# A change to a kernel

A Trainium2 kernel in raw Bass. Each change is traced through the code before it is run; then its result is given, and at the end why.

## The inputs

From the reference program:

~~~python
kernel_name = 'mk_cond_resid_d1_seqx_r4_8652c8'
_drawn_inputs = setup_inputs
def setup_inputs(seed: int=0):
    np.random.seed(seed)
    _w = jnp.asarray
    def _rec_inputs():
        import jax
        import jax.numpy as jnp
        _rk = jax.random.key(seed)
        x = 0.0001044 + 1 * jax.random.normal(jax.random.fold_in(_rk, 1), (32, 256, 256), jnp.float32)
        _lenS = 256 - jax.random.randint(jax.random.fold_in(_rk, 7), (32,), 0, max(1, 256 // 4) + 1, jnp.int32)
        _lenS2 = 256 - jax.random.randint(jax.random.fold_in(_rk, 8), (32,), 0, max(1, 256 // 4) + 1, jnp.int32)
        cond_1024 = 0.00141218 + 0.997886 * jax.random.normal(jax.random.fold_in(_rk, 11), (32, 256), jnp.float32)
        return (x, cond_1024)
    x, cond_1024 = _rec_inputs()
    def _L0_cond_setup():
        import jax, jax.numpy as jnp
        import numpy as np
        B, T, C = (64, 128, 256)
        key = jax.random.key(seed)
        ks = jax.random.split(key, 17)
        s_in = 1.0 / np.sqrt(C)
        def lin(kw, kb, fan_in):
            s = 1.0 / np.sqrt(fan_in)
            W = jax.random.uniform(kw, (C, fan_in), jnp.float32, -s, s)
            b = jax.random.uniform(kb, (C,), jnp.float32, -s, s)
            return (W, b)
        Wxz, bxz = lin(ks[0], ks[1], C)
        Whz, bhz = lin(ks[2], ks[3], C)
        Wxr, bxr = lin(ks[4], ks[5], C)
        Whr, bhr = lin(ks[6], ks[7], C)
        Wxh, bxh = lin(ks[8], ks[9], C)
        Whh, bhh = lin(ks[10], ks[11], C)
        Whq, bhq = lin(ks[12], ks[13], C)
        X = jax.random.normal(ks[14], (B, T, C), jnp.float32)
        h0 = jax.random.normal(ks[15], (B, C), jnp.float32)
        return {'X': X, 'h0': h0, 'Wxz': Wxz, 'bxz': bxz, 'Whz': Whz, 'bhz': bhz, 'Wxr': Wxr, 'bxr': bxr, 'Whr': Whr, 'bhr': bhr, 'Wxh': Wxh, 'bxh': bxh, 'Whh': Whh, 'bhh': bhh, 'Whq': Whq, 'bhq': bhq}
    _L0_cond_all = _L0_cond_setup()
    _L0_cond_in = {k: v for k, v in _L0_cond_all.items() if k in ('Wxz', 'bxz', 'Whz', 'bhz', 'Wxr', 'bxr', 'Whr', 'bhr', 'Wxh', 'bxh', 'Whh', 'bhh', 'Whq', 'bhq')}
    del _L0_cond_all
    return {'x': x, 'cond_1024': cond_1024, 'L0_cond_Wxz': _L0_cond_in['Wxz'], 'L0_cond_bxz': _L0_cond_in['bxz'], 'L0_cond_Whz': _L0_cond_in['Whz'], 'L0_cond_bhz': _L0_cond_in['bhz'], 'L0_cond_Wxr': _L0_cond_in['Wxr'], 'L0_cond_bxr': _L0_cond_in['bxr'], 'L0_cond_Whr': _L0_cond_in['Whr'], 'L0_cond_bhr': _L0_cond_in['bhr'], 'L0_cond_Wxh': _L0_cond_in['Wxh'], 'L0_cond_bxh': _L0_cond_in['bxh'], 'L0_cond_Whh': _L0_cond_in['Whh'], 'L0_cond_bhh': _L0_cond_in['bhh'], 'L0_cond_Whq': _L0_cond_in['Whq'], 'L0_cond_bhq': _L0_cond_in['bhq']}
def setup_inputs(seed=0):
    import zlib
    import numpy as np
    out = dict(_drawn_inputs(seed))
    spreads = {}
    factors = {'L0_cond_bxz': 21.65,
     'L0_cond_Whz': 3.845,
     'L0_cond_bhz': 23.279,
     'L0_cond_Wxr': 8.0,
     'L0_cond_bxr': 64.0,
     'L0_cond_Whr': 40.972,
     'L0_cond_bhr': 64.0,
     'L0_cond_bxh': 3.155,
     'L0_cond_bhh': 3.53}
    for name, (base, spread) in spreads.items():
        noise = np.random.default_rng([zlib.crc32(name.encode()), seed]).standard_normal(out[name].shape)
        drawn = base * np.exp(spread * noise) if base else spread * noise
        out[name] = jnp.asarray(drawn.astype(out[name].dtype))
    for name, factor in factors.items():
        out[name] = (out[name] * factor).astype(out[name].dtype)
    return out
~~~

## The kernel

This version passes the check below.

~~~python
import concourse.bass as bass
from concourse import mybir
from contextlib import ExitStack
B = 32
T = 256
C = 256
P = 128
K = C // P
NQ = P // B
CS = 2
NC = T // CS
W = CS * B
SLOTS = 2 * CS
NIT = NC // 2
PAD = 2
DMA = 16
R, N, Z = range(3)
ROUNDS = 24
WCOLS = 192
AHEAD = [((1, 0),)] + [((0, 0), (1, 0), (1, 1))] * (SLOTS - 1)
def gru_kernel(nc, xt, xr, h0t, wx, whz, whr, whh, whq, bxh, bq, out):
    fp32 = mybir.dt.float32
    bf16 = mybir.dt.bfloat16
    ALU = mybir.AluOpType
    ACT = mybir.ActivationFunctionType
    ctx = ExitStack()
    with ctx:
        def sb(name, shape, dt=fp32):
            return ctx.enter_context(nc.sbuf_tensor(name, shape, dt))
        def banks(name, n):
            return ctx.enter_context(nc.psum_tensor(name, [P, n, 512], fp32))
        def sem(name):
            return ctx.enter_context(nc.semaphore(name))
        wx_sb = sb("wx_sb", [P, 3, K, C])
        whz_sb = sb("whz_sb", [P, K, C])
        whr_sb = sb("whr_sb", [P, K, C])
        whh_sb = sb("whh_sb", [P, K, C])
        whq_sb = sb("whq_sb", [P, K, C])
        bxh_sb = sb("bxh_sb", [P, 2, K, 3])
        b_sb = sb("b_sb", [P, K, 3])
        bq_sb = sb("bq_sb", [P, P])
        ones_sb = sb("ones_sb", [P, WCOLS], bf16)
        act_warm = sb("act_warm", [1, 1])
        res_seen = sb("res_seen", [1, 1])
        xt_sb = sb("xt_sb", [P, 2, K, W])
        xres_sb = sb("xres_sb", [P, 2, P])
        o_sb = sb("o_sb", [P, 2, P])
        h_sb = sb("h_sb", [P, K, SLOTS, B])
        r_sb = sb("r_sb", [P, K, B])
        rh_sb = sb("rh_sb", [P, K, B])
        z_sb = sb("z_sb", [P, K, B])
        zh_sb = sb("zh_sb", [P, K, B])
        c_sb = sb("c_sb", [P, K, B])
        u_sb = sb("u_sb", [P, K, B])
        r_ps = banks("r_ps", K)
        c_ps = banks("c_ps", K)
        z_ps = [banks(f"z_ps{p}", 1) for p in range(2)]
        y_ps = [banks(f"y_ps{p}", 1) for p in range(2)]
        s_wx = [sem(f"s_wx{gate}") for gate in (R, N, Z)]
        s_whz = sem("s_whz")
        s_whr = sem("s_whr")
        s_whh = sem("s_whh")
        s_whq = sem("s_whq")
        s_b = sem("s_b")
        s_bq = sem("s_bq")
        s_init = sem("s_init")
        s_xt = [sem(f"s_xt{p}") for p in range(2)]
        s_rows = [sem(f"s_rows{p}") for p in range(2)]
        s_ones = sem("s_ones")
        s_warm = sem("s_warm")
        s_bias = sem("s_bias")
        s_seed0 = sem("s_seed0")
        s_seed_r = sem("s_seed_r")
        s_seed_c = sem("s_seed_c")
        s_seed_z = sem("s_seed_z")
        s_seed_y = sem("s_seed_y")
        s_xt_used = sem("s_xt_used")
        s_r_ps = [sem(f"s_r_ps{o}") for o in range(K)]
        s_z_ps = sem("s_z_ps")
        s_c_ps = [sem(f"s_c_ps{o}") for o in range(K)]
        s_y_ps = sem("s_y_ps")
        s_r = [sem(f"s_r{o}") for o in range(K)]
        s_z = sem("s_z")
        s_c = [sem(f"s_c{o}") for o in range(K)]
        s_rh = [sem(f"s_rh{k}") for k in range(K)]
        s_u = [sem(f"s_u{k}") for k in range(K)]
        s_h = [sem(f"s_h{k}") for k in range(K)]
        s_zh = sem("s_zh")
        s_res = sem("s_res")
        block = ctx.enter_context(nc.Block())
        @block.sync
        def _(sp):
            sp.dma_start(xt_sb[:, 0], xt[PAD]).then_inc(s_xt[0], DMA)
            for gate in (R, N, Z):
                sp.dma_start(wx_sb[:, gate], wx[gate]).then_inc(s_wx[gate], DMA)
            sp.dma_start(xt_sb[:, 1], xt[PAD + 1]).then_inc(s_xt[1], DMA)
            sp.dma_start(bq_sb[:], bq).then_inc(s_bq, DMA)
            sp.dma_start(whq_sb[:], whq).then_inc(s_whq, DMA)
            for p in range(2):
                sp.dma_start(xres_sb[:, p], xr[p]).then_inc(s_rows[p], DMA)
            with sp.Fori(0, NIT) as i:
                for p in range(2):
                    c = i * 2 + p
                    sp.wait_ge(s_xt_used, c + 1)
                    sp.dma_start(xt_sb[:, p], xt[c + 2 + PAD]).then_inc(s_xt[p], DMA)
                    sp.wait_ge(s_res, c * CS + 2 * CS)
                    sp.dma_start(out[c], o_sb[:, p]).then_inc(s_rows[p], DMA)
                    sp.dma_start(xres_sb[:, p], xr[c + PAD]).then_inc(s_rows[p], DMA)
            for p in range(2):
                sp.wait_ge(s_res, (NC + p + 2) * CS)
                sp.dma_start(out[NC + p], o_sb[:, p]).then_inc(s_rows[p], DMA)
            for p in range(2):
                sp.wait_ge(s_xt[p], DMA * (NIT + 1))
                sp.wait_ge(s_rows[p], DMA * 2 * (NIT + 1))
        @block.scalar
        def _(act):
            act.dma_start(bxh_sb[:], bxh).then_inc(s_b, DMA)
            act.dma_start(h_sb[:, :, SLOTS - 1], h0t).then_inc(s_init, DMA)
            act.dma_start(whr_sb[:], whr).then_inc(s_whr, DMA)
            act.dma_start(whz_sb[:], whz).then_inc(s_whz, DMA)
            act.dma_start(whh_sb[:], whh).then_inc(s_whh, DMA)
            act.wait_ge(s_ones, 1)
            nc.scalar.activation(act_warm[:], ones_sb[0:1, 0:1], ACT.Sigmoid)
            def seed(ps, gate):
                return nc.scalar.copy(ps, b_sb[:, :, gate:gate + 1].to_broadcast([P, K, W]))
            def z_view(p):
                return z_ps[p][:, 0, 0:K * W].rearrange("p (o c) -> p o c", o=K)
            def seed_y(p):
                return nc.scalar.copy(y_ps[p][:, 0, 0:P], bq_sb[:])
            act.wait_ge(s_bias, 1)
            act.wait_ge(s_warm, 1)
            seed(r_ps[:, :, 0:W], R).then_inc(s_seed0, 1)
            seed(c_ps[:, :, 0:W], N).then_inc(s_seed0, 1)
            seed(c_ps[:, :, W:2 * W], N).then_inc(s_seed_c, CS)
            seed(z_view(0), Z).then_inc(s_seed0, 1)
            seed(z_view(1), Z).then_inc(s_seed_z, CS)
            act.wait_ge(s_warm, 2)
            act.wait_ge(s_bq, DMA)
            act.wait_ge(s_whq, DMA)
            seed_y(1).then_inc(s_seed_y, CS)
            with act.Fori(0, NIT) as i:
                for u in range(SLOTS):
                    t = i * SLOTS + u
                    p, s = divmod(u, CS)
                    here = slice(B * u, B * u + B)
                    for o in range(K):
                        act.wait_ge(s_r_ps[o], t + 1)
                        nc.scalar.activation(r_sb[:, o], r_ps[:, o, here], ACT.Sigmoid).then_inc(s_r[o], 1)
                    if s == 0:
                        seed(r_ps[:, :, W * (1 - p):W * (1 - p) + W], R).then_inc(s_seed_r, CS)
                    act.wait_ge(s_z_ps, t + 1)
                    nc.scalar.activation(z_sb[:], z_view(p)[:, :, B * s:B * s + B], ACT.Sigmoid).then_inc(s_z, 1)
                    if s == CS - 1:
                        act.wait_ge(s_res, t + CS)
                        seed_y(p).then_inc(s_seed_y, CS)
                    for o in range(K):
                        act.wait_ge(s_c_ps[o], t + 1)
                        nc.scalar.activation(c_sb[:, o], c_ps[:, o, here], ACT.Tanh).then_inc(s_c[o], 1)
                    if s == CS - 1:
                        act.wait_ge(s_xt[p], (i + 2) * DMA)
                        for o in range(K):
                            act.wait_ge(s_c[o], t + 1)
                        seed(c_ps[:, :, W * p:W * p + W], N).then_inc(s_seed_c, CS)
                        seed(z_view(p), Z).then_inc(s_seed_z, CS)
        @block.vector
        def _(dve):
            nc.vector.memset(ones_sb[:], 1.0).then_inc(s_ones, 1)
            dve.wait_ge(s_b, DMA)
            nc.vector.tensor_tensor(b_sb[:], bxh_sb[:, 0], bxh_sb[:, 1], ALU.add).then_inc(s_bias, 1)
            dve.wait_ge(s_init, DMA)
            for k in range(K):
                nc.vector.memset(u_sb[:, k], 0.0).then_inc(s_u[k], 1)
                nc.vector.memset(h_sb[:, k, CS], 0.0).then_inc(s_h[k], 1)
            nc.vector.memset(res_seen[:], 0.0).then_inc(s_res, CS)
            def residual(p, chunk, row_dmas):
                dve.wait_ge(s_rows[p], row_dmas)
                dve.wait_ge(s_y_ps, chunk + PAD + 1)
                nc.vector.tensor_tensor(o_sb[:, p], y_ps[p][:, 0, 0:P], xres_sb[:, p], ALU.add).then_inc(s_res, CS)
            with dve.Fori(0, NIT) as i:
                for u in range(SLOTS):
                    t = i * SLOTS + u
                    p, s = divmod(u, CS)
                    old = h_sb[:, :, (u - 1) % SLOTS]
                    new = h_sb[:, :, u]
                    for k in range(K):
                        dve.wait_ge(s_r[k], t + 1)
                        if u > 0:
                            dve.wait_ge(s_h[k], t + 1)
                        nc.vector.tensor_tensor(rh_sb[:, k], r_sb[:, k], old[:, k], ALU.mult).then_inc(s_rh[k], 1)
                    dve.wait_ge(s_z, t + 1)
                    nc.vector.tensor_tensor(zh_sb[:], z_sb[:], old, ALU.mult).then_inc(s_zh, 1)
                    for k in range(K):
                        dve.wait_ge(s_c[k], t + 1)
                        nc.vector.scalar_tensor_tensor(u_sb[:, k], z_sb[:, k], 1.0, c_sb[:, k],
                                                       ALU.subtract, ALU.mult, reverse0=True).then_inc(s_u[k], 1)
                    dve.wait_ge(s_zh, t + 1)
                    for k in range(K):
                        dve.wait_ge(s_u[k], t + 2)
                        nc.vector.tensor_tensor(new[:, k], zh_sb[:, k], u_sb[:, k], ALU.add).then_inc(s_h[k], 1)
                    if s == 0:
                        residual(p, i * 2 + p - PAD, i * (2 * DMA) + DMA)
            for p in range(2):
                residual(p, NC + p - PAD, NIT * (2 * DMA) + DMA)
        @block.tensor
        def _(pe):
            def mm(ps, weights, moving, start=False, **kw):
                return nc.tensor.matmul(ps, weights, moving, start=start, stop=False, skip_group_check=True, **kw)
            def columns(ps, cols, w, k, o, moving, start=False):
                for j in range(NQ):
                    last = mm(ps[B * j:B * j + B, cols], w[:, k, P * o + B * j:P * o + B * j + B], moving,
                              start=start, tile_position=(0, B * j))
                return last
            def x_piece(p, gate, piece):
                o, k = divmod(piece, K)
                if gate == Z:
                    ps, cols = z_ps[p][:, 0], slice(W * o, W * o + W)
                else:
                    ps, cols = (r_ps if gate == R else c_ps)[:, o], slice(W * p, W * p + W)
                return columns(ps, cols, wx_sb[:, gate], k, o, xt_sb[:, p, k])
            def y_piece(p, k):
                for j in range(NQ):
                    half, step = divmod(j, CS)
                    last = mm(y_ps[p][B * j:B * j + B, 0, 0:P], h_sb[:, k, CS * p + step], whq_sb[:, k, P * half:P * half + P],
                              tile_position=(0, B * j))
                return last
            def r_part(u, k, o, moving):
                return columns(r_ps[:, o], slice(B * u, B * u + B), whr_sb, k, o, moving)
            warm_banks = [ps[:, o] for ps in (r_ps, c_ps) for o in range(K)]
            warm_banks += [ps[p][:, 0] for ps in (z_ps, y_ps) for p in range(2)]
            pe.wait_ge(s_ones, 1)
            for ps in warm_banks:
                warm = mm(ps[:, 0:P], ones_sb[:, 0:P], ones_sb[:, 0:P], start=True)
            warm.then_inc(s_warm, 1)
            spare = y_ps[1][:, 0, 2 * P:2 * P + WCOLS]
            for n in range(ROUNDS):
                for j in range(NQ):
                    warm = mm(spare[B * j:B * j + B], ones_sb[:, B * j:B * j + B], ones_sb[:], start=True,
                              tile_position=(0, B * j))
                if n == ROUNDS - 2:
                    warm.then_inc(s_y_ps, 1)
            warm.then_inc(s_warm, 1)
            pe.wait_ge(s_xt[0], DMA)
            for gate in (R, N, Z):
                pe.wait_ge(s_seed0, gate + 1)
                if gate == N:
                    pe.wait_ge(s_seed_c, CS)
                pe.wait_ge(s_wx[gate], DMA)
                for o in range(K):
                    for k in range(K):
                        ps = z_ps[0][:, 0, W * o:W * o + W] if gate == Z else (r_ps if gate == R else c_ps)[:, o, 0:W]
                        last = mm(ps, wx_sb[:, gate, k, P * o:P * o + P], xt_sb[:, 0, k])
            last.then_inc(s_xt_used, 1)
            pe.wait_ge(s_whr, DMA)
            pe.wait_ge(s_init, DMA)
            for k, o in AHEAD[0]:
                r_part(0, k, o, h_sb[:, k, SLOTS - 1])
            pe.wait_ge(s_whz, DMA)
            pe.wait_ge(s_whh, DMA)
            pe.wait_ge(s_xt[1], DMA)
            with pe.Fori(1, T + 1, SLOTS) as first:
                for u in range(SLOTS):
                    done = first + u if u else first
                    p, s = divmod(u, CS)
                    q = 1 - p
                    old = h_sb[:, :, (u - 1) % SLOTS]
                    pieces = (2 * s, 2 * s + 1)
                    if u == 0:
                        pe.wait_ge(s_u[1], done)
                        r_part(u, 1, 0, u_sb[:, 1])
                        pe.wait_ge(s_h[0], done)
                        r_part(u, 0, 0, old[:, 0]).then_inc(s_r_ps[0], 1)
                        r_part(u, 0, 1, old[:, 0])
                        pe.wait_ge(s_h[1], done)
                        r_part(u, 1, 1, old[:, 1]).then_inc(s_r_ps[1], 1)
                    else:
                        pe.wait_ge(s_u[0], done)
                        r_part(u, 0, 0, u_sb[:, 0])
                        pe.wait_ge(s_u[1], done)
                        r_part(u, 1, 0, u_sb[:, 1]).then_inc(s_r_ps[0], 1)
                        r_part(u, 1, 1, u_sb[:, 1])
                        pe.wait_ge(s_h[0], done)
                        r_part(u, 0, 1, old[:, 0]).then_inc(s_r_ps[1], 1)
                    if s == 0:
                        pe.wait_ge(s_seed_c, done)
                    x_piece(q, N, pieces[0])
                    if u > 0:
                        pe.wait_ge(s_h[1], done)
                    for o in range(K):
                        for k in range(K):
                            z_mm = columns(z_ps[p][:, 0], slice(W * o + B * s, W * o + B * s + B), whz_sb, k, o, old[:, k])
                    z_mm.then_inc(s_z_ps, 1)
                    x_piece(q, N, pieces[1])
                    if s == 0:
                        pe.wait_ge(s_seed_z, done)
                    x_piece(q, Z, pieces[0])
                    for k in range(K):
                        pe.wait_ge(s_rh[k], done)
                        for o in range(K):
                            c_mm = columns(c_ps[:, o], slice(B * u, B * u + B), whh_sb, k, o, rh_sb[:, k])
                            if k == K - 1:
                                c_mm.then_inc(s_c_ps[o], 1)
                    x_piece(q, Z, pieces[1])
                    if s == 0:
                        pe.wait_ge(s_seed_r, done)
                    for piece in pieces:
                        x_mm = x_piece(q, R, piece)
                    if s == CS - 1:
                        x_mm.then_inc(s_xt_used, 1)
                    pe.wait_ge(s_zh, done)
                    for k, o in AHEAD[(u + 1) % SLOTS]:
                        r_part((u + 1) % SLOTS, k, o, zh_sb[:, k])
                    if s == 0:
                        pe.wait_ge(s_seed_y, done)
                    y_mm = y_piece(q, s)
                    if s == CS - 1:
                        y_mm.then_inc(s_y_ps, 1)
            pe.wait_ge(s_seed_y, T + 1)
            for k in range(K):
                pe.wait_ge(s_h[k], T + 1)
            for k in range(K):
                y_mm = y_piece(1, k)
            y_mm.then_inc(s_y_ps, 1)
def kernel(x, cond_1024, L0_cond_Wxz, L0_cond_bxz, L0_cond_Whz, L0_cond_bhz, L0_cond_Wxr, L0_cond_bxr,
           L0_cond_Whr, L0_cond_bhr, L0_cond_Wxh, L0_cond_bxh, L0_cond_Whh, L0_cond_bhh, L0_cond_Whq,
           L0_cond_bhq):
    import numpy as np
    import concourse.bacc as bacc
    from concourse.bass_utils import run_bass_kernel_spmd
    def contraction_first(w):
        return np.asarray(w).T.reshape(K, P, C).transpose(1, 0, 2)
    x = np.asarray(x)
    def gate_biases(*b):
        return np.stack([np.asarray(v) for v in b]).reshape(3, K, P).transpose(2, 1, 0)
    chunks = x.transpose(2, 1, 0).reshape(K, P, NC, W).transpose(2, 1, 0, 3)
    rows = x.reshape(B, NC, CS, K, P).transpose(1, 3, 2, 0, 4).reshape(NC, P, P)
    arrays = {
        "xt": np.pad(chunks, ((PAD, PAD), (0, 0), (0, 0), (0, 0))),
        "xr": np.pad(rows, ((PAD, 0), (0, 0), (0, 0))),
        "h0t": np.asarray(cond_1024).T.reshape(K, P, B).transpose(1, 0, 2),
        "wx": np.stack([contraction_first(w) for w in (L0_cond_Wxr, L0_cond_Wxh, L0_cond_Wxz)]),
        "whz": contraction_first(L0_cond_Whz),
        "whr": contraction_first(L0_cond_Whr),
        "whh": contraction_first(L0_cond_Whh),
        "whq": contraction_first(L0_cond_Whq),
        "bxh": np.stack([gate_biases(L0_cond_bxr, L0_cond_bxh, L0_cond_bxz),
                         gate_biases(L0_cond_bhr, L0_cond_bhh, L0_cond_bhz)], axis=1),
        "bq": np.repeat(np.asarray(L0_cond_bhq).reshape(K, P), CS * B, axis=0),
    }
    nc = bacc.Bacc("TRN2", target_bir_lowering=False, num_devices=1)
    args, feed = [], {}
    for name, a in arrays.items():
        a = np.ascontiguousarray(a)
        feed[f"in_{name}_dram"] = a
        args.append(nc.dram_tensor(f"in_{name}_dram", a.shape, mybir.dt.from_np(a.dtype),
                                   kind="ExternalInput").ap())
    args.append(nc.dram_tensor("out_dram", (NC + PAD, P, P), mybir.dt.float32, kind="ExternalOutput").ap())
    gru_kernel(nc, *args)
    r = run_bass_kernel_spmd(nc, [feed], core_ids=[0])
    rows = r.results[0]["out_dram"][PAD:]
    return rows.reshape(NC, K, CS, B, P).transpose(3, 0, 2, 1, 4).reshape(B, T, C)
~~~

## The check

Each version is built for the chip and then run in the instruction-level simulator with its race detector on. The run must end, and the outputs must be finite and agree with the reference within bounds. A version can fail by a data race, a semaphore race, a deadlock, NaN or inf, wrong values, a read of memory that it has not written, or a refusal by the build. The simulator fills memory that was never written with NaN and refuses most reads of bytes that still belong to an earlier tile.

## Change 1, to the kernel above

~~~diff
--- before.py
+++ after.py
@@ -46,16 +46,17 @@
         xres_sb = sb("xres_sb", [P, 2, P])
         o_sb = sb("o_sb", [P, 2, P])
         h_sb = sb("h_sb", [P, K, SLOTS, B])
-        r_sb = sb("r_sb", [P, K, B])
         rh_sb = sb("rh_sb", [P, K, B])
         z_sb = sb("z_sb", [P, K, B])
         zh_sb = sb("zh_sb", [P, K, B])
-        c_sb = sb("c_sb", [P, K, B])
         u_sb = sb("u_sb", [P, K, B])
         r_ps = banks("r_ps", K)
         c_ps = banks("c_ps", K)
         z_ps = [banks(f"z_ps{p}", 1) for p in range(2)]
         y_ps = [banks(f"y_ps{p}", 1) for p in range(2)]
+        spare = slice(P, P + B)
+        r_out = [[y_ps[1 - p][:, 0, spare], y_ps[p][:, 0, spare]] for p in range(2)]
+        c_out = [[z_ps[p][:, 0, spare], y_ps[p][:, 0, P + B:P + 2 * B]] for p in range(2)]
         s_wx = [sem(f"s_wx{gate}") for gate in (R, N, Z)]
         s_whz = sem("s_whz")
         s_whr = sem("s_whr")
@@ -144,18 +145,20 @@
                     p, s = divmod(u, CS)
                     here = slice(B * u, B * u + B)
                     for o in range(K):
+                        if s == CS - 1 and o == K - 1:
+                            act.wait_ge(s_res, t + CS)
                         act.wait_ge(s_r_ps[o], t + 1)
-                        nc.scalar.activation(r_sb[:, o], r_ps[:, o, here], ACT.Sigmoid).then_inc(s_r[o], 1)
+                        nc.scalar.activation(r_out[p][o], r_ps[:, o, here], ACT.Sigmoid).then_inc(s_r[o], 1)
                     if s == 0:
                         seed(r_ps[:, :, W * (1 - p):W * (1 - p) + W], R).then_inc(s_seed_r, CS)
                     act.wait_ge(s_z_ps, t + 1)
                     nc.scalar.activation(z_sb[:], z_view(p)[:, :, B * s:B * s + B], ACT.Sigmoid).then_inc(s_z, 1)
                     if s == CS - 1:
-                        act.wait_ge(s_res, t + CS)
+                        act.wait_ge(s_rh[K - 1], t + 1)
                         seed_y(p).then_inc(s_seed_y, CS)
                     for o in range(K):
                         act.wait_ge(s_c_ps[o], t + 1)
-                        nc.scalar.activation(c_sb[:, o], c_ps[:, o, here], ACT.Tanh).then_inc(s_c[o], 1)
+                        nc.scalar.activation(c_out[p][o], c_ps[:, o, here], ACT.Tanh).then_inc(s_c[o], 1)
                     if s == CS - 1:
                         act.wait_ge(s_xt[p], (i + 2) * DMA)
                         for o in range(K):
@@ -186,12 +189,12 @@
                         dve.wait_ge(s_r[k], t + 1)
                         if u > 0:
                             dve.wait_ge(s_h[k], t + 1)
-                        nc.vector.tensor_tensor(rh_sb[:, k], r_sb[:, k], old[:, k], ALU.mult).then_inc(s_rh[k], 1)
+                        nc.vector.tensor_tensor(rh_sb[:, k], r_out[p][k], old[:, k], ALU.mult).then_inc(s_rh[k], 1)
                     dve.wait_ge(s_z, t + 1)
                     nc.vector.tensor_tensor(zh_sb[:], z_sb[:], old, ALU.mult).then_inc(s_zh, 1)
                     for k in range(K):
                         dve.wait_ge(s_c[k], t + 1)
-                        nc.vector.scalar_tensor_tensor(u_sb[:, k], z_sb[:, k], 1.0, c_sb[:, k],
+                        nc.vector.scalar_tensor_tensor(u_sb[:, k], z_sb[:, k], 1.0, c_out[p][k],
                                                        ALU.subtract, ALU.mult, reverse0=True).then_inc(s_u[k], 1)
                     dve.wait_ge(s_zh, t + 1)
                     for k in range(K):
@@ -231,10 +234,10 @@
             for ps in warm_banks:
                 warm = mm(ps[:, 0:P], ones_sb[:, 0:P], ones_sb[:, 0:P], start=True)
             warm.then_inc(s_warm, 1)
-            spare = y_ps[1][:, 0, 2 * P:2 * P + WCOLS]
+            other = y_ps[1][:, 0, 2 * P:2 * P + WCOLS]
             for n in range(ROUNDS):
                 for j in range(NQ):
-                    warm = mm(spare[B * j:B * j + B], ones_sb[:, B * j:B * j + B], ones_sb[:], start=True,
+                    warm = mm(other[B * j:B * j + B], ones_sb[:, B * j:B * j + B], ones_sb[:], start=True,
                               tile_position=(0, B * j))
                 if n == ROUNDS - 2:
                     warm.then_inc(s_y_ps, 1)
~~~

### Trace

1. Hunks in order.
 - Allocation: `r_sb` and `c_sb` go. `spare` is columns 128:160. `r_out[p]` is columns 128:160 of `y_ps[1-p]`, then of `y_ps[p]`. `c_out[p]` is columns 128:160 of `z_ps[p]`, then 160:192 of `y_ps[p]`.
 - ScalarE: the sigmoid of r writes `r_out`, with a wait on `s_res` placed before o=1 when s=1. `seed_y(p)` waits on `s_rh[1]` where it waited on `s_res`. Tanh writes `c_out`.
 - VectorE: the `rh_sb` and `u_sb` instructions read the PSUM copies.
 - TensorE: the local `spare` is renamed `other` (`y_ps[1]`, columns 256:448).

2. Space and names. z data uses columns 0:128 (K*W = 2*64), y data uses 0:128, and the warm-up uses 0:128 and 256:448, so no bytes overlap with 128:192. The slice `spare` is defined before both lists use it, and the TensorE body uses `other` at its only place.

3. Operand legality. ScalarE reads and writes fp32 PSUM, which is allowed. The `rh_sb` product has one PSUM input (`r_out`) and one SBUF input (`old`). The `u_sb` instruction has `z_sb` in SBUF and `c_out` in PSUM. The Trainium skill's PSUM page allows one PSUM tensor input on VectorE, and each has one. Shapes are all [128, 32].

4. First reads. `r_out[p][k]` is read after `s_r[k] >= t+1`, raised by the sigmoid that writes it. `c_out[p][k]` is read after `s_c[k] >= t+1`. No byte is read unwritten. The accumulate bits are not altered by ScalarE writes, and no matmul writes columns 128:192 after the start.

5. Moved wait: can it deadlock? At t=1, o=1 waits for `s_res >= 3`. The initial memset gives 2 and the residual in step 0 gives 4. That residual needs `s_rows[0] >= 16` and `s_y_ps >= 1`, which the loads and the warm-up give. At t=3 the need is 5; the step 2 residual needs `s_y_ps >= 2`, raised at the end of TensorE step 1, and gives 6. TensorE step 1 needs `s_rh` and `s_zh` of step 1 only, not step 2. At t=255 the need is 257; residuals through step 254 give 2+128*2 = 258. No cycle arises. `s_rh[1] >= t+1` before `seed_y(p)` comes from VectorE once both sigmoids are done, and needs nothing later from ScalarE.

6. Sharing is now a matter of banks. The PSUM page says any two different engines on one bank and quadrant collide even at disjoint columns. The kernel's own lines keep that rule: `if gate == N: pe.wait_ge(s_seed_c, CS)` orders matmuls on columns 0:W after a seed of W:2W. All new accesses span all four quadrants, so each bank is checked.

7. `y_ps[q]` with the first sigmoid of step t. The earlier TensorE writes there are `y_piece` and the warm-up, issued before the r matmuls that raise `s_r_ps[0]`, and matmuls complete in order. When s=0, VectorE read `c_out[q][1]` in step t-1; TensorE passed `s_u[1] >= t+1` before raising `s_r_ps[0]`, so that read is finished. The step's own `y_piece(q, s)` follows the waits on both `s_rh`, so the VectorE read of `r_out[p][0]` is over. Ordered.

8. `y_ps[p]` with the second sigmoid. At s=0, the last `y_piece(p, 1)` is from step t-1 and precedes on TensorE. At s=1, the residual of step t-1 read this bank, and the new `s_res` wait covers it: at t=1 the value 3 requires the step 0 residual. `seed_y(p)` against the read of `r_out[p][1]` is covered by `act.wait_ge(s_rh[K - 1], t + 1)`. Tanh o=1 follows `s_c_ps[1]`, which follows TensorE's wait on `s_rh[1]`. During that tanh TensorE writes `y_ps[q]`, another bank. Ordered.

9. `z_ps[p]` with tanh o=0. TensorE's z matmuls of step t precede `s_c_ps[0]`, and its `x_piece(q, Z)` goes to the other bank. Its next z writes to `z_ps[p]` come after `s_h[1]` of this step or after the next `s_seed_z` with the h waits. TensorE is ordered with both the tanh and the VectorE read.

10. `z_ps[p]` between ScalarE and VectorE: what separates the `u_sb[:, 0]` read of `c_out[p][0]` from the next ScalarE access? At s=0 the next one is the z sigmoid of step t+1, after `s_z_ps`, which follows `s_h[1]`. At s=1 it is in the same step:
 `seed(z_view(p), Z).then_inc(s_seed_z, CS)`.
 Take t=1, p=0. VectorE waits `s_c[0] >= 2`, then reads `z_ps[0]` columns 128:160. ScalarE, after raising `s_c[0]`, runs tanh o=1, waits `s_xt[0] >= 32`, waits `s_c[0] >= 2` and `s_c[1] >= 2`, seeds `c_ps`, then writes `z_ps[0]` columns 0:128.

11. Does any of those waits carry the VectorE read? `s_c` is ScalarE's own. `s_xt[0] >= 32` comes from the load issued on `s_xt_used >= 1`, raised in the prologue. In a middle trip, i=10, t=41, `s_xt[0] >= 192` comes from the load for c=20, issued after `s_xt_used >= 21`, raised at the end of step 39. That is before the step 41 tanh. `s_c_ps[1]` is raised from `s_rh` and matmuls, not from `s_u`. No wait on `s_u[0]` exists on ScalarE. So the read and the seed have only `s_c[0]` as a common ancestor; the same holds for t=3 on `z_ps[1]` and through t=255.

12. How close are they in time? Tanh o=1 and the c seed stand between, so VectorE usually finishes first. That is timing, not an order. The bytes are disjoint, so values would be right if the accesses do not overlap. In the old code `c_sb` was in SBUF and this seed had no VectorE partner.

13. Weighing. Bytes, counts, legality and the y banks close. The one open pair is the VectorE read of `c_out[p][0]` against the ScalarE seed of `z_view(p)` in the same bank, first met at t=1. An ordering-based race detector at bank granularity should report it; one that looks only at real overlap or exact bytes would not. The forecast is a PSUM bank conflict.

Verdict before the run: it fails with a data race (chance of passing: 24 in 100).

### Result

The version failed with a data race.

~~~text
PsumBankConflict: PSUM bank conflict (core 0): Activation WRITE(z_ps0) and the earlier DVE READ(z_ps0) both use PSUM bank 4, partitions 0-31, and nothing orders them: the earlier instruction is DVE instruction #19 and engine Activation is only synchronized with DVE instructions through #17.
Prior Instruction I-288 : DVE TensorScalarPtr wait:S[s_c0]>=R[DVE_tmp_262] out=[dt.float32@u_sb_set:[[64, 128], [1, 32]]] in=[dt.float32@z_sb_set:[[64, 128], [1, 32]], 1, dt.float32@z_ps0_set+128:[[512, 128], [1, 32]]] op0=AluOpType.subtract reverse0=True op1=AluOpType.mult reverse1=False apply_transpose=False is_tensor_scalar_addr=False is_scalar_tensor_tensor=True is_tensor_tensor_scan=False negate_second_output=False  update:S[s_u0]++1
Current Instruction I-195 : ACT TensorCopy out=[dt.float32@z_ps0_set:[[512, 128], [1, 128]]] in=[dt.float32@b_sb_set+2:[[6, 128], [3, 2], [0, 64]]]  update:S[s_seed_z]+=2
~~~

## Trying a fix

Steps 10 and 11 of the trace already found this fault. DVE instruction #19 is step 1's read of `c_out[0][0]`, the one that raises `s_u0`. The Activation write is `seed(z_view(p), Z)` on bank 4. Synchronization through #17 reaches only the `s_rh[1]` product, so the seed needs `s_u[0] >= t + 2`.

~~~diff
--- before.py
+++ after.py
@@ -165,4 +165,5 @@
                             act.wait_ge(s_c[o], t + 1)
                         seed(c_ps[:, :, W * p:W * p + W], N).then_inc(s_seed_c, CS)
+                        act.wait_ge(s_u[0], t + 2)
                         seed(z_view(p), Z).then_inc(s_seed_z, CS)
         @block.vector
~~~

The memset puts `s_u[0]` at 1 and step t raises it to t + 2, so the wait counts exactly the read. That read needs `s_c[0]` and `s_z`, both raised before the wait, so no deadlock follows. The next increment needs the next tanh, which ScalarE issues after this wait. At s=0 the chain through `s_h` and `s_z_ps` holds, and recounting the y banks finds no open pair. A hidden conflict elsewhere is the remaining risk. Chance of passing: 90 in 100.

The patched version passed the check.

The pass confirms that the added wait supplies the missing order and that no second fault was hidden behind the first in this check; the patched version was not run on a chip. The patch cures the fault with one line and keeps both results in PSUM. It gives up the possible overlap of the z seed with the first u instruction.

## Why change 1 failed

The rule, from the message and the Trainium skill's PSUM page: two engines on one bank and quadrant must be ordered even at disjoint columns. Before the change the tanh result was in `c_sb` in SBUF, so VectorE did not touch the z banks.

A chip is exposed too: the page says an actual overlap raises `PSUM_COLLISION` and colliding readers mostly get wrong data. Whether the accesses overlap there was not run.

The trace in hindsight. The forecast was right, and steps 10 and 11 decided it. Recounted, 192 for `s_xt[0]` and 21 for `s_xt_used` at t=41 hold, as do 257 against 258 at t=255. Step 11 overstates with "have only `s_c[0]` as a common ancestor": ScalarE also waits on `s_rh[K - 1]`, which orders it after an earlier VectorE instruction of the same step, still two short of the read. The doubt in steps 12 and 13 is settled: the message names a shared bank and partitions 0-31, and the two accesses share no bytes. The pass of the patched version supports the closures of the y banks in steps 7 and 8, in the simulator only.

To carry over. When a ScalarE result moves from SBUF into spare columns of a PSUM bank, list every later access to that bank, in the quadrants used, by any engine other than the reader of the result, ScalarE itself included, and check that it is ordered, directly or through a chain of waits, after the semaphore raised by the reader of the result, not only after the one raised by its writer. The write of the result must likewise be ordered against the other engines' accesses to that bank and quadrant, those that come before it included.
